# A change to a kernel

A Trainium2 kernel in raw Bass. Each change is traced through the code before it is run; then its result is given, and at the end why.

## The inputs

From the reference program:

~~~python
kernel_name = 'mk_seq_postln_d1_jaxref_r4_62a1d0'
~~~

The reference program's inputs, by name, type and shape:

~~~text
L0_attn_x: float32 [8, 512, 512]
L0_attn_in_proj_w: float32 [1536, 512]
L0_attn_in_proj_b: float32 [1536]
L0_attn_short_w: float32 [1536, 1, 3]
L0_attn_short_b: float32 [1536]
L0_attn_mlp_w0: float32 [64, 3]
L0_attn_mlp_b0: float32 [64]
L0_attn_sin_freq: float32 [1, 64]
L0_attn_mlp_w1: float32 [64, 64]
L0_attn_mlp_b1: float32 [64]
L0_attn_mlp_w2: float32 [64, 64]
L0_attn_mlp_b2: float32 [64]
L0_attn_mlp_w3: float32 [512, 64]
L0_attn_filter_bias: float32 [512]
L0_attn_out_proj_w: float32 [512, 512]
L0_attn_out_proj_b: float32 [512]
L0_ffn_wq_gate: int32 [1408, 512]
L0_ffn_s_gate: float32 [1408]
L0_ffn_wq_up: int32 [1408, 512]
L0_ffn_s_up: float32 [1408]
L0_ffn_wq_down: int32 [512, 1408]
L0_ffn_s_down: float32 [512]
~~~

## The kernel

This version passes the check below. Parts that the changes do not touch are left out, as marked.

~~~python
from contextlib import ExitStack
import concourse.bass as bass
from concourse import mybir
P = 128
NSEQ, L, D = 8, 512, 512
HID = 1408
TB = L // P
CB = D // P
HB = HID // P
TAPS = 3
ORDER = 64
HALVES = 2 * NSEQ
W = 2 * P
EPS = 1e-5
ZERO_POINT = 128.0
V, X1, X0 = 0, 1, 2
COLS = {V: 2, X1: 1, X0: 0}
MAGIC = 12582912.0
TWO_PI = 6.283185307179586
TWO_PI_HI = 6.28125
PI_BELOW = 3.1415925
LN1, LN2 = 0, 1
# ... lines 23 to 27 left out
ALU = mybir.AluOpType
ACT = mybir.ActivationFunctionType
NFLOAT, NCODE, CODE_SLOTS = 18, 35, 5
def unit(n, beat):
    m, q = (n - 4, HB - 2 + beat) if beat < 2 else (n - 3, beat - 2)
    return (m, q) if 0 <= m < HALVES else None
def before(m, q):
    return (m, q - 1) if q else (m - 1, HB - 1)
PAIRS_OF_BEAT = [[(0, 0)], [(0, 1), (0, 2)], [(0, 3)], [(1, 1)], [(1, 2)], [(1, 3)], [(2, 2)], [(2, 3)], [(3, 3)], [], []]
PROJECTION_OF_BEAT = {1: (0, V), 2: (0, X1), 3: (1, V), 4: (1, X1), 5: (0, X0), 6: (1, X0)}
INVERSE_OF_BEAT = {2: 0, 5: 1, 8: 2}
SPECTRUM_OF_BEAT = {0: (0, 1), 3: (2,), 6: (3,)}
def shared(n, beat):
    ips, out, steps = n < HALVES, 0 <= n - 2 < HALVES, []
    if beat == 0 and 0 <= n - 3 < HALVES:
        steps += [("x2t", n - 3, 0), ("x2t", n - 3, 1)]
    if beat in (6, 7) and out:
        steps += [("op", n - 2, beat - 6)]
    if beat in PROJECTION_OF_BEAT and ips:
        steps += [("ip", n, *PROJECTION_OF_BEAT[beat])]
    if beat in (7, 8) and ips:
# ... lines 49 to 51 left out
    if beat in INVERSE_OF_BEAT and 1 <= n <= HALVES:
        steps += [("iv", n - 1, INVERSE_OF_BEAT[beat])]
    if beat in (9, 10) and n > 0 and n % 2 == 1 and n + 1 < HALVES:
        steps += [("xt", (n + 1) // 2, 2 * (beat - 9) + b) for b in range(2)]
    return steps
READER = {"ip": "conv", "iv": "y", "op": "ln1", "tv": "vsplit", "xt": "xsplit", "x2t": "x2split"}
def readers(products):
    steps = []
    for kind, *at in products:
        steps += [(READER[kind], *at)]
        if kind == "ip" and at[2] == X1:
            steps += [("v1", at[0], at[1])]
    return steps
# ... lines 65 to 68 left out
    steps = []
# ... lines 70 to 113 left out
    if beat in (7, 8) and out:
# ... lines 115 to 117 left out
    if beat in (9, 10):
        steps += readers([p for p in shared(n, beat) if p[0] == "xt"])
    for i, ready in enumerate((1, 4, 7, 10)):
        if beat == ready and convs:
            steps += [("psplit", n - 1, i)]
    if beat == 10 and n % 2 == 1 and n + 3 < HALVES:
        steps += [("xload", (n + 3) // 2, tb) for tb in range(TB)]
    return steps
STAGE_OF_BEAT = {0: (2, 3), 1: (4, ), 2: (5, ), 3: (6, ), 4: (7, ), 5: (8, 9), 6: (10, 11), 7: (12, 13), 8: (14, ), 9: (15, ),
                 10: (16, 17)}
def setup_steps(n, beat):
    steps = []
    if n == 0:
        steps += {0: [("sin", 1)], 1: [("net", 2)], 2: [("sin", 2)] + [("kmm", d) for d in range(TB)]}.get(beat, [])
        steps += [("stage", k) for k in STAGE_OF_BEAT[beat]]
        steps += [("spec", beat - 3, r) for r in range(2)] if beat in (3, 4, 5, 6) else []
    first = {0: 2 * beat - 20, 1: 2 + (3 * beat + 1) // 2, 2: 19 + (3 * beat + 1) // 2}.get(n, NCODE)
    after = {0: 2 * beat - 18, 1: 2 + (3 * beat + 4) // 2, 2: 19 + (3 * beat + 4) // 2}.get(n, NCODE)
    return steps + [("code", k) for k in range(max(first, 0), min(after, NCODE))]
def program():
    steps = [("net", 0), ("xt", 0, 0), ("xt", 0, 1), ("xsplit", 0, 0), ("xsplit", 0, 1), ("xt", 0, 2), ("xt", 0, 3), ("stage", 0),
             ("sin", 0), ("xsplit", 0, 2), ("xsplit", 0, 3), ("net", 1), ("stage", 1), ("bias", )]
    for n in range(HALVES + 4):
        for beat in range(HB):
            steps += beat_steps(n, beat) + setup_steps(n, beat)
    return steps
def count(steps, *kinds):
    return {s: k for k, s in enumerate(s for s in steps if s[0] in kinds)}
def build(nc, x, win, wout, wg, wu, wd, fwd, shifted, inv, decay, z_pos, w0, w1, w2, w3, net_cols, fbias,
          conv_w, conv_cols, gate_cols, up_cols, down_row, out_row, identity, out):
    ctx = ExitStack()
    with ctx:
        def sb(name, shape, dt):
            return ctx.enter_context(nc.sbuf_tensor(name, shape, dt))
        def sem(name):
            return ctx.enter_context(nc.semaphore(name))
        steps = program()
        use = count(steps, "xt", "ip", "tv", "iv", "op", "x2t")
        convs = count(steps, "conv")
        made = count(steps, "mul", "ln2")
        temp = {s: k for k, s in enumerate(s for s in steps if s[0] == "ln2" or s[0] == "mul" and (s[2] or s[4]))}
        win_hi, win_lo = (sb(f"win_{n}", [P, CB, 3 * D], F32R) for n in ("hi", "lo"))
        wout_hi, wout_lo = (sb(f"wout_{n}", [P, CB, D], F32R) for n in ("hi", "lo"))
        wg_sb, wu_sb = (sb(f"w{n}_sb", [P, CB, HID], BF16) for n in "gu")
        wd_sb = sb("wd_sb", [P, 3, D], F32R)
        fwd_hi, fwd_lo = (sb(f"fwd_{n}", [P, 2 * P], F32R) for n in ("hi", "lo"))
        inv_parts = sb("inv_parts", [P, 2, 2, P], F32R)
# ... lines 165 to 167 left out
        out_bias = sb("out_bias", [P, D], F32)
# ... lines 169 to 172 left out
        net = sb("net", [ORDER, 4], F32)
# ... lines 174 to 178 left out
        cx0 = sb("cx0", [P, CB, L], F32)
        vT_hi, vT_lo = (sb(f"vT_{n}", [P, TB, W], F32R) for n in ("hi", "lo"))
        acc = sb("acc", [P, TB, 2, W], F32)
# ... lines 182 to 185 left out
        x2 = sb("x2", [P, TB, D], F32)
        x2T_hi, x2T_lo = (sb(f"x2T_{n}", [P, CB, L], F16) for n in ("hi", "lo"))
        hid = sb("hid", [P, 2, W], F32)
# ... lines 189 to 193 left out
        gate_up = [ctx.enter_context(nc.psum_tensor(f"gate_up{n}", [P, 2, W], F32)) for n in range(2)]
        down = [ctx.enter_context(nc.psum_tensor(f"down{n}", [P, D], F32)) for n in range(2)]
        spectrum = [ctx.enter_context(nc.psum_tensor(f"spectrum{n}", [P, 2, W], F32)) for n in range(2)]
        bank = [ctx.enter_context(nc.psum_tensor(f"bank{n}", [P, D], F32)) for n in range(2)]
        wd_scratch = nc.dram_tensor("wd_scratch", (HID, D), F32).ap()
        ident_in, consts_in, taps_in, late_in, decay_in = (sem(f"{n}_in") for n in ("ident", "consts", "taps", "late", "decay"))
        staged = [sem(f"staged{n}") for n in range(4)]
        code_in = [sem(f"code_in{n}") for n in range(CODE_SLOTS)]
        wd_saved = [sem(f"wd_saved{n}") for n in range(CODE_SLOTS)]
        wd_in = [sem(f"wd_in{n}") for n in range(3)]
        x_in = [sem(f"x_in{n}") for n in range(TB)]
        res_in = [sem(f"res_in{n}") for n in range(TB)]
        stored = [sem(f"stored{n}") for n in range(TB)]
        stage_hi, stage_used, code_done = sem("stage_hi"), sem("stage_used"), sem("code_done")
        bias_step, half_set, table_set = sem("bias_step"), sem("half_set"), sem("table_set")
        net_mm, net_step, net_sin = sem("net_mm"), sem("net_step"), sem("net_sin")
        k_mm, k_done, filt_mm, filt_done = sem("k_mm"), sem("k_done"), sem("filt_mm"), sem("filt_done")
        bank_ready, spectrum_ready = sem("bank_ready"), sem("spectrum_ready")
        gate_up_ready, down_done = sem("gate_up_ready"), sem("down_done")
        bank_read, made_done = sem("bank_read"), sem("made_done")
        temp_added = sem("temp_added")
        x_hi_done = sem("x_hi_done")
        tap2_done, tap1_done, v1_done = sem("tap2_done"), sem("tap1_done"), sem("v1_done")
        v_hi_done, acc_hi_done, acc_lo_done = sem("v_hi_done"), sem("acc_hi_done"), sem("acc_lo_done")
        y_step, z_hi_done, z_lo_done = sem("y_step"), sem("z_hi_done"), sem("z_lo_done")
        res_biased, x2_hi_done = sem("res_biased"), sem("x2_hi_done")
        silu_done, h_done, h_hi_done, h_lo_done = sem("silu_done"), sem("h_done"), sem("h_hi_done"), sem("h_lo_done")
        ln_stat, ln_mean, ln_var, ln_rstd, ln_shift, ln_done = (
            [sem(f"ln{w}_{n}") for w in (1, 2)] for n in ("stat", "mean", "var", "rstd", "shift", "done"))
        def f32(ap):
            return ap.bitcast(F32)
        def flat(ap):
            return ap.rearrange("p a b -> p (a b)")
        def rows(kb):
            return slice(kb * P, (kb + 1) * P)
# ... lines 229 to 240 left out
        def float_slot(k):
            src, hi, _ = floats[k]
            if len(src.shape) == 3:
                return x2[:, k % 4, :2 * src.shape[-1]].rearrange("p (a c) -> p a c", a=2)
            return x2[:, k % 4, :src.shape[-1]]
# ... lines 246 to 249 left out
                for kb in range(CB):
                    codes.append((src[rows(kb), a:b], b - a, dst[:, kb, a:b]))
            for j in range(a // P, b // P):
                down_code[j] = len(codes)
                codes.append((wd[rows(j), :], D, None))
        code_slots = [flat(x2T_lo[:, 0:2, :].bitcast(F32)), flat(x2T_lo[:, 2:4, :].bitcast(F32)),
                      flat(x2T_hi[:, 2:4, :].bitcast(F32)), x2[:, 2, :], x2[:, 3, :]]
        saves_before = [[sum(codes[c][2] is None for c in range(n, k, CODE_SLOTS)) for k in range(NCODE + 1)]
                        for n in range(CODE_SLOTS)]
        assert len(floats) == NFLOAT and len(codes) == NCODE
        gate_codes = {0: down_code[0], 4: down_code[4], 8: down_code[8]}
        small_w = flat(hid[:ORDER, :, :])[:, :3 * ORDER].rearrange("p (a b) -> p a b", a=3)
        fwd_shifted = x2T_hi[:, :, :].bitcast(F32)
        filter_k = acc[:, :, :, :].rearrange("p d r c -> p d (r c)")
        arg = flat(tmp[:ORDER, 0, :, :]).rearrange("p (a b) -> p a b", a=4)
        turns = flat(tmp[:ORDER, 1, :, :]).rearrange("p (a b) -> p a b", a=4)
        four = [flat(gate_up[0][:, :, :]), flat(gate_up[1][:, :, :]), down[0][:, :], down[1][:, :]]
        def temp_of(step):
            return tmp[:, temp[step] % 4, :, :]
        def z_of(n, i):
            if n % 2 == 0:
                return za_hi[:, :, rows(i)], za_lo[:, :, rows(i)]
            return zb_hi[:, i % 2, :, :], zb_lo[:, i % 2, :, :]
        def pair_block(m, b):
            return 2 * (m % 2) + b
        block = ctx.enter_context(nc.Block())
        @block.sync
        def _(sp):
            def load_x(s, tb):
                if s:
                    sp.wait_ge(bank_ready, use["xt", s - 1, tb] + 1)
                row = (s * TB + tb) * P
                sp.dma_start(xstage[:, tb, :], x[row:row + P, :]).then_inc(x_in[tb], 16)
            def load_float(k):
                if k >= 4:
                    sp.wait_ge(stage_used, k - 3)
                sp.dma_start(float_slot(k), floats[k][0]).then_inc(staged[k % 4], 16)
            def load_code(k):
                src, cols, _ = codes[k]
                n = k % CODE_SLOTS
                if k < CODE_SLOTS and n >= 3:
                    sp.wait_ge(stage_used, NFLOAT)
                elif k >= CODE_SLOTS and codes[k - CODE_SLOTS][2] is None:
                    sp.wait_ge(wd_saved[n], 16 * saves_before[n][k])
                elif k >= CODE_SLOTS:
                    sp.wait_ge(code_done, k - CODE_SLOTS + 1)
                sp.dma_start(code_slots[n][:, :cols].bitcast(I32), src).then_inc(code_in[n], 16)
            def save_down(k):
                j = next(j for j, c in down_code.items() if c == k)
                sp.wait_ge(code_done, k + 1)
                sp.dma_start(wd_scratch[rows(j), :], code_slots[k % CODE_SLOTS]).then_inc(wd_saved[k % CODE_SLOTS], 16)
            def load_down(index):
                j, n = index % HB, index % 3
                if index < HB:
                    slot = down_code[j] % CODE_SLOTS
                    sp.wait_ge(wd_saved[slot], 16 * saves_before[slot][down_code[j] + 1])
                if index >= 3:
                    sp.wait_ge(down_done, index - 2)
                sp.dma_start(f32(wd_sb[:, n, :]), wd_scratch[rows(j), :]).then_inc(wd_in[n], 16)
            for tb in range(TB):
                load_x(0, tb)
            for k in range(4):
                load_float(k)
            for d in range(TB):
                sp.dma_start(filter_k[:, d, :], decay[rows(d), :]).then_inc(decay_in, 16)
            sp.dma_start(flat(tmp[:1, 2, :, :]), fbias).then_inc(decay_in, 16)
            sp.dma_start(fwd_shifted[:, 0, :], fwd).then_inc(decay_in, 16)
            sp.dma_start(fwd_shifted[:, 1, :], shifted).then_inc(decay_in, 16)
            sp.dma_start(gate_scale[:, :], gate_cols).then_inc(late_in, 16)
            sp.dma_start(up_scale[:, :], up_cols).then_inc(late_in, 16)
            for k in range(4, 10):
                load_float(k)
            for k in range(3):
                load_code(k)
            for k in range(10, NFLOAT):
                load_float(k)
            sp.wait_ge(k_mm, TB)
            sp.dma_start(down_scale[:, :], down_row).then_inc(late_in, 16)
            sp.dma_start(out_bias[:, :], out_row).then_inc(late_in, 16)
            for tb in range(TB):
                load_x(1, tb)
            load_code(3)
            load_code(4)
            for kind, *at in steps:
                if kind == "xload":
                    load_x(*at)
                elif kind == "code":
                    k, = at
                    if codes[k][2] is None:
                        save_down(k)
                    if k and k - 1 + CODE_SLOTS < NCODE:
                        load_code(k - 1 + CODE_SLOTS)
                elif kind == "wdload":
                    m, q = at
                    index = HB * m + q
                    for n in ((0, 1, 2) if index == 0 else (index + 2,)):
                        if n < HB * HALVES:
                            load_down(n)
                elif kind == "store":
                    m, b = at
                    tb = pair_block(m, b)
                    sp.wait_ge(ln_done[LN2], 2 * m + b + 1)
                    row = (m // 2 * TB + tb) * P
                    sp.dma_start(out[row:row + P, :], x2[:, tb, :]).then_inc(stored[tb], 16)
                elif kind == "resid":
                    m, b = at
                    tb = pair_block(m, b)
                    if m >= 2:
                        sp.wait_ge(stored[tb], 16 * (m // 2))
                    elif m == 1:
                        sp.wait_ge(code_done, NCODE)
                        for n in (3, 4):
                            sp.wait_ge(wd_saved[n], 16 * saves_before[n][NCODE])
                    row = (m // 2 * TB + tb) * P
                    sp.dma_start(x2[:, tb, :], x[row:row + P, :]).then_inc(res_in[tb], 16)
            for tb in range(TB):
                sp.wait_ge(stored[tb], 16 * NSEQ)
        @block.scalar
        def _(act):
            A = nc.scalar.activation
            act.dma_start(ident[:, :], identity).then_inc(ident_in, 16)
            act.dma_start(down_scale[:3, :], z_pos).then_inc(consts_in, 16)
            act.dma_start(small_w[:3, 0, :], w0).then_inc(consts_in, 16)
            act.dma_start(net[:, :], net_cols).then_inc(consts_in, 16)
            act.dma_start(small_w[:, 1, :], w1).then_inc(consts_in, 16)
            act.dma_start(small_w[:, 2, :], w2).then_inc(consts_in, 16)
            act.dma_start(out_bias[:ORDER, :], w3).then_inc(consts_in, 16)
            act.dma_start(taps[:, :, :], conv_w).then_inc(taps_in, 16)
            act.dma_start(in_out_bias[:, :, :], conv_cols).then_inc(taps_in, 16)
            act.wait_ge(half_set, 1)
            A(shift[:, 0, :], minus_half[:, :], ACT.Sin).then_inc(table_set, 1)
            for kind, *at in steps:
                if kind == "stage":
# ... lines 383 to 385 left out
                elif kind == "sin":
                    layer, = at
                    act.wait_ge(net_step, 6 * (layer + 1))
                    A(arg, arg, ACT.Sin).then_inc(net_sin, 1)
                elif kind == "spec":
                    d, r = at
                    act.wait_ge(filt_mm, 2 * d + r + 1)
                    A(filt[:, d, r, :], four[(2 * d + r) % 4], ACT.Copy).then_inc(filt_done, 1)
                elif kind == "code":
                    k, = at
                    _, cols, dst = codes[k]
                    slot = code_slots[k % CODE_SLOTS][:, :cols]
                    act.wait_ge(code_in[k % CODE_SLOTS], 16 * (k // CODE_SLOTS) + 16)
                    A(slot if dst is None else dst, slot.bitcast(I32), ACT.Copy, bias=-ZERO_POINT).then_inc(code_done, 1)
                elif kind == "xsplit":
                    s, tb = at
# ... lines 402 to 405 left out
                elif kind == "conv":
                    n, c, t = at
                    q = COLS[t] * CB + 2 * (n % 2) + c
                    k = use["ip", n, c, t]
                    act.wait_ge(bank_ready, k + 1)
                    if t == V and n > 0:
                        act.wait_ge(bank_ready, use["tv", n - 1, 1] + 1)
                    elif t == X1:
                        act.wait_ge(v1_done, 2 * n + c)
                    elif t == X0 and n >= 2:
                        act.wait_ge(z_lo_done, TB * (n - 1))
                    if n == 0 and c == 0:
                        act.wait_ge(bias_step, 6)
                    dst = (cv[:, c, :], cx1[:, :], cx0[:, 2 * (n % 2) + c, :])[t]
                    for a, b in ((0, 1), (1, 2), (2, L)):
                        last = A(dst[:, a:b], bank[k % 2][:, a:b], ACT.Identity, scale=taps[:, q, 2:3],
                                 bias=conv_bias[:, min(a, 2), q:q + 1])
                    last.then_inc(tap2_done, 1)
                elif kind == "vsplit":
                    n, jp = at
                    k = use["tv", n, jp]
                    act.wait_ge(bank_ready, k + 1)
                    if n > 0:
                        act.wait_ge(spectrum_ready, TB * (n - 1) + 2 * jp + 2)
                    A(flat(vT_hi[:, 2 * jp:2 * jp + 2, :]), bank[k % 2][:, :], ACT.Copy).then_inc(v_hi_done, 1)
                elif kind == "psplit":
                    n, i = at
                    act.wait_ge(temp_added, temp["mul", n, i, i, 1] + 1)
                    if 4 * n + i >= 2:
                        act.wait_ge(bank_ready, use["iv", n - (i < 2), (i + 2) % 4] + 1)
                    A(acc_hi[:, i % 2, :, :], acc[:, i, :, :], ACT.Copy).then_inc(acc_hi_done, 1)
                elif kind == "z":
                    n, i = at
                    act.wait_ge(y_step, 2 * (TB * n + i) + 2)
# ... lines 440 to 444 left out
                    elif h == 1 and s > 0:
                        act.wait_ge(bank_ready, use["op", 2 * s - 1, i] + 1)
                    A(z_of(n, i)[0], cx0[:, 2 * h:2 * h + 2, rows(i)], ACT.Copy).then_inc(z_hi_done, 1)
                elif kind == "norm":
                    w, m = at
                    act.wait_ge(ln_shift[w], m + 1)
                    for b in range(2):
                        tb = pair_block(m, b)
                        A(x2[:, tb, :], x2[:, tb, :], ACT.Identity, scale=rstd[:, w, b:b + 1],
                          bias=shift[:, w, b:b + 1]).then_inc(ln_done[w], 1)
                elif kind == "x2split":
                    m, b = at
                    k = use["x2t", m, b]
                    act.wait_ge(bank_ready, k + 1)
                    if m >= 2:
                        act.wait_ge(gate_up_ready, HB * (m - 1))
                    elif m == 0:
                        act.wait_ge(wd_saved[2], 16 * saves_before[2][NCODE])
                    src = bank[k % 2][:, :].rearrange("p (c t) -> p c t", c=CB)
                    A(x2T_hi[:, :, rows(pair_block(m, b))], src, ACT.Copy).then_inc(x2_hi_done, 1)
                elif kind == "silu":
                    m, q = at
                    k = HB * m + q
                    act.wait_ge(gate_up_ready, k + 1)
                    if k == 0:
                        act.wait_ge(late_in, 64)
                    if k >= 2:
                        act.wait_ge(h_lo_done, k - 1)
                    A(hid[:, k % 2, :], gate_up[k % 2][:, 0, :], ACT.Silu, scale=gate_scale[:, q:q + 1]).then_inc(silu_done, 1)
                elif kind == "hhi":
                    m, q = at
                    k = HB * m + q
                    act.wait_ge(h_done, k + 1)
                    if k >= 2:
                        act.wait_ge(down_done, k - 1)
                    A(hid_hi[:, k % 2, :], hid[:, k % 2, :], ACT.Copy).then_inc(h_hi_done, 1)
        @block.gpsimd
        def _(pool):
            G = nc.gpsimd
            G.memset(minus_half[:, :], -0.5).then_inc(half_set, 1)
            for kind, *at in steps:
                if kind == "stage":
                    k, = at
                    pool.wait_ge(stage_hi, k + 1)
                    _, hi, lo = floats[k]
                    G.tensor_tensor(lo, float_slot(k), f32(hi), ALU.subtract).then_inc(stage_used, 1)
                elif kind == "v1":
                    n, c = at
                    pool.wait_ge(bank_read, use["ip", n, c, X1] + 1)
                    G.tensor_tensor(cv[:, c, :], cv[:, c, :], cx1[:, :], ALU.mult).then_inc(v1_done, 1)
                elif kind == "acc":
                    n, j, i, part = at
                    first, second = ("mul", n, j, i, 0), ("mul", n, j, i, 1)
                    if part == 0 and j:
                        pool.wait_ge(made_done, made[first] + 1)
                        pool.wait_ge(temp_added, temp["mul", n, j - 1, i, 1] + 1)
                        G.tensor_tensor(acc[:, i, :, :], acc[:, i, :, :], temp_of(first), ALU.add).then_inc(temp_added, 1)
                    elif part:
                        pool.wait_ge(made_done, made[second] + 1)
                        if j:
                            pool.wait_ge(temp_added, temp[first] + 1)
                        t = temp_of(second)
                        G.tensor_tensor(acc[:, i, 0, :], acc[:, i, 0, :], t[:, 1, :], ALU.subtract)
                        G.tensor_tensor(acc[:, i, 1, :], acc[:, i, 1, :], t[:, 0, :], ALU.add).then_inc(temp_added, 1)
                elif kind == "psplit":
                    n, i = at
# ... lines 511 to 530 left out
                    G.tensor_tensor(x2[:, tb, :], x2[:, tb, :], flat(temp_of(("ln2", m, b))), ALU.add).then_inc(temp_added, 1)
# ... lines 532 to 537 left out
        def _(dve):
            Vv = nc.vector
            TT, STT, TS = Vv.tensor_tensor, Vv.scalar_tensor_tensor, Vv.tensor_scalar
            for kind, *at in steps:
                if kind == "bias":
                    dve.wait_ge(taps_in, 32)
                    done = 0
                    for row, tap, base in ((0, 2, in_out_bias[:, 1, :]), (1, 1, conv_bias[:, 0, :]), (2, 0, conv_bias[:, 1, :])):
                        TT(conv_bias[:, row, :], in_out_bias[:, 0, :], taps[:, :, tap], ALU.mult).then_inc(bias_step, 1)
                        dve.wait_ge(bias_step, done + 1)
                        TT(conv_bias[:, row, :], conv_bias[:, row, :], base, ALU.add).then_inc(bias_step, 1)
                        dve.wait_ge(bias_step, done + 2)
                        done += 2
                elif kind == "net":
                    layer, = at
                    step = 6 * layer
                    if layer == 0:
                        dve.wait_ge(consts_in, 96)
                    dve.wait_ge(net_mm, layer + 1)
                    src = four[0][:ORDER, :].rearrange("p (a b) -> p a b", a=4)
                    TS(arg, src, net[:, layer:layer + 1], net[:, 3:4], ALU.add, ALU.mult).then_inc(net_step, 1)
                    dve.wait_ge(net_step, step + 1)
                    TS(turns, arg, 1.0 / TWO_PI, MAGIC, ALU.mult, ALU.add).then_inc(net_step, 1)
                    dve.wait_ge(net_step, step + 2)
                    TS(turns, turns, -MAGIC, None, ALU.add).then_inc(net_step, 1)
                    dve.wait_ge(net_step, step + 3)
                    STT(out=arg, in0=turns, scalar=-TWO_PI_HI, in1=arg, op0=ALU.mult, op1=ALU.add).then_inc(net_step, 1)
                    dve.wait_ge(net_step, step + 4)
                    STT(out=arg, in0=turns, scalar=TWO_PI_HI - TWO_PI, in1=arg, op0=ALU.mult, op1=ALU.add).then_inc(net_step, 1)
                    dve.wait_ge(net_step, step + 5)
                    TS(arg, arg, PI_BELOW, -PI_BELOW, ALU.min, ALU.max).then_inc(net_step, 1)
                elif kind == "kmm":
                    d, = at
# ... lines 571 to 583 left out
                elif kind == "conv":
# ... lines 585 to 591 left out
                    STT(out=dst[:, 1:], in0=src[:, :L - 1], scalar=taps[:, q, 1:2], in1=dst[:, 1:],
                        op0=ALU.mult, op1=ALU.add).then_inc(tap1_done, 1)
                    dve.wait_ge(tap1_done, number + 1)
                    STT(out=dst[:, 2:], in0=src[:, :L - 2], scalar=taps[:, q, 0:1], in1=dst[:, 2:],
                        op0=ALU.mult, op1=ALU.add).then_inc(bank_read, 1)
                elif kind == "vsplit":
                    n, jp = at
                    k = use["tv", n, jp]
                    dve.wait_ge(v_hi_done, 2 * n + jp + 1)
                    TT(flat(vT_lo[:, 2 * jp:2 * jp + 2, :]), bank[k % 2][:, :], f32(flat(vT_hi[:, 2 * jp:2 * jp + 2, :])),
                       ALU.subtract).then_inc(bank_read, 1)
                elif kind == "mul":
                    n, j, i, part = at
                    h = n % 2
                    dve.wait_ge(spectrum_ready, TB * n + j + 1)
                    if n == 0:
                        dve.wait_ge(filt_done, 2 * TB)
                    step = ("mul", *at)
                    if step not in temp:
                        if n:
                            dve.wait_ge(acc_lo_done, TB * (n - 1) + i + 1)
                        dst = acc[:, i, :, :]
                    else:
                        if temp[step] >= 4:
                            dve.wait_ge(temp_added, temp[step] - 3)
                        dst = temp_of(step)
                    k_part = filt[:, i - j, part:part + 1, h * W:(h + 1) * W].to_broadcast([P, 2, W])
                    TT(dst, spectrum[j % 2][:, :, :], k_part, ALU.mult).then_inc(made_done, 1)
                elif kind == "y":
                    n, i = at
                    h = n % 2
                    k = use["iv", n, i]
                    dve.wait_ge(bank_ready, k + 1)
                    dve.wait_ge(bank_read, use["ip", n, 1, X0] + 1)
                    number = TB * n + i
                    y = cx0[:, 2 * h:2 * h + 2, rows(i)]
                    sums = bank[k % 2][:, :].rearrange("p (c l t) -> p c l t", c=2, l=2)
                    TT(y_low[:, :, :], sums[:, :, 1, :], y, ALU.mult).then_inc(y_step, 1)
                    dve.wait_ge(y_step, 2 * number + 1)
                    TT(y, sums[:, :, 0, :], y, ALU.mult).then_inc(bank_read, 1)
                    dve.wait_ge(bank_read, k + 1)
                    TT(y, y, y_low[:, :, :], ALU.add).then_inc(y_step, 1)
                elif kind == "ln1":
                    m, b = at
# ... lines 636 to 686 left out
                elif kind == "hlo":
                    m, q = at
                    k = HB * m + q
                    dve.wait_ge(h_hi_done, k + 1)
                    TT(hid_lo[:, k % 2, :], hid[:, k % 2, :], f32(hid_hi[:, k % 2, :]), ALU.subtract).then_inc(h_lo_done, 1)
        @block.tensor
        def _(pe):
            mm = nc.tensor.matmul
            def three(out_ap, terms):
                last, n = None, len(terms)
                for k, (ah, al, bh, bl) in enumerate(terms):
                    mm(out_ap, ah, bh, start=k == 0, stop=False)
                    mm(out_ap, ah, bl, start=False, stop=False)
                    last = mm(out_ap, al, bh, start=False, stop=k == n - 1)
                return last
            def free_bank(k):
                if k >= 2:
                    pe.wait_ge(bank_read, k - 1)
                return bank[k % 2]
            for kind, *at in steps:
                if kind == "net":
                    layer, = at
                    pe.wait_ge(net_sin, layer) if layer else pe.wait_ge(consts_in, 96)
                    rhs = down_scale[:3, :] if layer == 0 else flat(arg)
                    lhsT = small_w[:3, 0, :] if layer == 0 else small_w[:, layer, :]
                    mm(four[0][:ORDER, :], lhsT, rhs, start=True, stop=True).then_inc(net_mm, 1)
                elif kind == "kmm":
                    d, = at
                    if d == 0:
                        pe.wait_ge(net_sin, 3)
                    mm(four[d], arg[:, d, :], out_bias[:ORDER, :], start=True, stop=True).then_inc(k_mm, 1)
                elif kind == "spec":
                    d, r = at
                    if d == 0:
                        pe.wait_ge(k_done, TB + 1)
                        pe.wait_ge(decay_in, 16 * (TB + 3))
                    if 2 * d + r >= 4:
                        pe.wait_ge(filt_done, 2 * d + r - 3)
                    dst, cs = four[(2 * d + r) % 4], rows(r)
                    last = mm(dst, fwd_shifted[:, 0, cs], filter_k[:, d, :], start=True, stop=d == 0)
                    if d:
                        last = mm(dst, fwd_shifted[:, 1, cs], filter_k[:, d - 1, :], start=False, stop=True)
                    last.then_inc(filt_mm, 1)
                elif kind == "ip":
                    n, c, t = at
# ... lines 732 to 751 left out
                elif kind == "tv":
                    n, jp = at
                    k = use["tv", n, jp]
                    dst = free_bank(k)
                    pe.wait_ge(v1_done, 2 * n + 2)
                    for j in range(2):
                        for c in range(2):
                            last = nc.tensor.transpose(dst[:, (2 * j + c) * P:(2 * j + c + 1) * P], cv[:, c, rows(2 * jp + j)],
                                                       ident[:, :])
                    last.then_inc(bank_ready, 1)
                elif kind == "fw":
                    n, j = at
                    k = TB * n + j
                    pe.wait_ge(bank_read, use["tv", n, j // 2] + 1)
                    if k >= 2:
                        pe.wait_ge(made_done, made["mul", n - (j < 2), (j + 2) % 4, 3, 1] + 1)
                    elif k == 0:
                        pe.wait_ge(filt_done, 2 * TB)
                        pe.wait_ge(stage_used, 7)
                    for r in range(2):
                        last = three(spectrum[k % 2][:, r, :], [(fwd_hi[:, rows(r)], fwd_lo[:, rows(r)], vT_hi[:, j, :],
                                                                 vT_lo[:, j, :])])
                    last.then_inc(spectrum_ready, 1)
                elif kind == "iv":
                    n, i = at
                    k = use["iv", n, i]
                    dst = free_bank(k)
                    pe.wait_ge(acc_lo_done, TB * n + i + 1)
                    if k == use["iv", 0, 0]:
                        pe.wait_ge(stage_used, 14)
                    for c in range(2):
                        both, high = dst[:, c * W:(c + 1) * W], dst[:, c * W:c * W + P]
# ... lines 784 to 840 left out
    cos, sin = np.cos(angle), np.sin(angle)
# ... lines 842 to 855 left out
    def columns(v, n):
        return v.reshape(n, P).T
# ... lines 858 to 870 left out
ORDER_OF_ARGUMENTS = ["x", "win", "wout", "wg", "wu", "wd", "fwd", "shifted", "inv", "decay", "z_pos", "w0", "w1", "w2",
                      "w3", "net_cols", "fbias", "conv_w", "conv_cols", "gate_cols", "up_cols", "down_row", "out_row",
                      "identity"]
def kernel(**inputs):
    import concourse.bacc as _bacc
    from concourse import mybir as _mybir
    from concourse.bass_utils import run_bass_kernel_spmd as _run
    arrays = {**shape_constants(), **layouts(inputs)}
    nc = _bacc.Bacc("TRN2", target_bir_lowering=False, num_devices=1, dynamic_dma_scratch_size=1024)
    args = [nc.dram_tensor(f"in_{n}", arrays[n].shape, _mybir.dt.from_np(arrays[n].dtype), kind="ExternalInput").ap()
            for n in ORDER_OF_ARGUMENTS]
    out = nc.dram_tensor("out", (NSEQ * L, D), _mybir.dt.float32, kind="ExternalOutput").ap()
    build(nc, *args, out)
    r = _run(nc, [{f"in_{n}": arrays[n] for n in ORDER_OF_ARGUMENTS}], core_ids=[0])
    return r.results[0]["out"].reshape(NSEQ, L, D)
~~~

## The check

Each version is built for the chip and then run in the instruction-level simulator with its race detector on. The run must end, and the outputs must be finite and agree with the reference within bounds. A version can fail by a data race, a semaphore race, a deadlock, NaN or inf, wrong values, a read of memory that it has not written, or a refusal by the build. The simulator fills memory that was never written with NaN and refuses most reads of bytes that still belong to an earlier tile.

## Change 1, to the kernel above

~~~diff
--- before.py
+++ after.py
@@ -123,20 +123,24 @@
     if beat == 10 and n % 2 == 1 and n + 3 < HALVES:
         steps += [("xload", (n + 3) // 2, tb) for tb in range(TB)]
     return steps
-STAGE_OF_BEAT = {0: (2, 3), 1: (4, ), 2: (5, ), 3: (6, ), 4: (7, ), 5: (8, 9), 6: (10, 11), 7: (12, 13), 8: (14, ), 9: (15, ),
-                 10: (16, 17)}
+STAGE_OF_BEAT = {0: (2, 3), 1: (4, 5, 6), 2: (7, 8), 3: (9, 10), 4: (11, 12), 5: (13, 14), 6: (15, ), 7: (16, ), 8: (17, )}
+SPEC_OF_BEAT = {(0, 7): (0, 0), (0, 8): (0, 1), (0, 9): (1, 0), (0, 10): (1, 1)}
 def setup_steps(n, beat):
     steps = []
     if n == 0:
-        steps += {0: [("sin", 1)], 1: [("net", 2)], 2: [("sin", 2)] + [("kmm", d) for d in range(TB)]}.get(beat, [])
-        steps += [("stage", k) for k in STAGE_OF_BEAT[beat]]
-        steps += [("spec", beat - 3, r) for r in range(2)] if beat in (3, 4, 5, 6) else []
-    first = {0: 2 * beat - 20, 1: 2 + (3 * beat + 1) // 2, 2: 19 + (3 * beat + 1) // 2}.get(n, NCODE)
-    after = {0: 2 * beat - 18, 1: 2 + (3 * beat + 4) // 2, 2: 19 + (3 * beat + 4) // 2}.get(n, NCODE)
+        steps += {1: [("sin", 0), ("net", 1)], 2: [("sin", 1)], 3: [("net", 2)], 4: [("sin", 2)],
+                  5: [("kmm", d) for d in range(TB)]}.get(beat, [])
+        steps += [("stage", k) for k in STAGE_OF_BEAT.get(beat, ())]
+    if n == 0 and beat >= 7:
+        steps += [("spec", *SPEC_OF_BEAT[n, beat])]
+    if n == 1 and beat < 2:
+        steps += [("spec", beat + 2, r) for r in range(2)]
+    first, after = ((beat - 5, beat - 4), (6 + (3 * beat) // 2, 6 + (3 * beat + 3) // 2),
+                    (22 + (3 * beat) // 2, 22 + (3 * beat + 3) // 2))[n] if n < 3 else (NCODE, NCODE)
     return steps + [("code", k) for k in range(max(first, 0), min(after, NCODE))]
 def program():
-    steps = [("net", 0), ("xt", 0, 0), ("xt", 0, 1), ("xsplit", 0, 0), ("xsplit", 0, 1), ("xt", 0, 2), ("xt", 0, 3), ("stage", 0),
-             ("sin", 0), ("xsplit", 0, 2), ("xsplit", 0, 3), ("net", 1), ("stage", 1), ("bias", )]
+    steps = [("xt", 0, 0), ("xt", 0, 1), ("xsplit", 0, 0), ("xsplit", 0, 1), ("stage", 0), ("stage", 1), ("xt", 0, 2),
+             ("xt", 0, 3), ("xsplit", 0, 2), ("xsplit", 0, 3), ("net", 0), ("bias", )]
     for n in range(HALVES + 4):
         for beat in range(HB):
             steps += beat_steps(n, beat) + setup_steps(n, beat)
@@ -155,7 +159,9 @@
         use = count(steps, "xt", "ip", "tv", "iv", "op", "x2t")
         convs = count(steps, "conv")
         made = count(steps, "mul", "ln2")
-        temp = {s: k for k, s in enumerate(s for s in steps if s[0] == "ln2" or s[0] == "mul" and (s[2] or s[4]))}
+        own = count([s for s in steps if s[0] == "mul" and s[1] < 2 and s[3] == TB - 1 and (s[2] or s[4])], "mul")
+        temp = {s: k for k, s in enumerate(s for s in steps if s[0] == "ln2" or s[0] == "mul" and (s[2] or s[4])
+                                           and s not in own)}
         win_hi, win_lo = (sb(f"win_{n}", [P, CB, 3 * D], F32R) for n in ("hi", "lo"))
         wout_hi, wout_lo = (sb(f"wout_{n}", [P, CB, D], F32R) for n in ("hi", "lo"))
         wg_sb, wu_sb = (sb(f"w{n}_sb", [P, CB, HID], BF16) for n in "gu")
@@ -197,6 +203,7 @@
         bank = [ctx.enter_context(nc.psum_tensor(f"bank{n}", [P, D], F32)) for n in range(2)]
         wd_scratch = nc.dram_tensor("wd_scratch", (HID, D), F32).ap()
         ident_in, consts_in, taps_in, late_in, decay_in = (sem(f"{n}_in") for n in ("ident", "consts", "taps", "late", "decay"))
+        w3_in = sem("w3_in")
         staged = [sem(f"staged{n}") for n in range(4)]
         code_in = [sem(f"code_in{n}") for n in range(CODE_SLOTS)]
         wd_saved = [sem(f"wd_saved{n}") for n in range(CODE_SLOTS)]
@@ -211,7 +218,7 @@
         bank_ready, spectrum_ready = sem("bank_ready"), sem("spectrum_ready")
         gate_up_ready, down_done = sem("gate_up_ready"), sem("down_done")
         bank_read, made_done = sem("bank_read"), sem("made_done")
-        temp_added = sem("temp_added")
+        temp_added, own_added = sem("temp_added"), sem("own_added")
         x_hi_done = sem("x_hi_done")
         tap2_done, tap1_done, v1_done = sem("tap2_done"), sem("tap1_done"), sem("v1_done")
         v_hi_done, acc_hi_done, acc_lo_done = sem("v_hi_done"), sem("acc_hi_done"), sem("acc_lo_done")
@@ -253,18 +260,20 @@
                 down_code[j] = len(codes)
                 codes.append((wd[rows(j), :], D, None))
         code_slots = [flat(x2T_lo[:, 0:2, :].bitcast(F32)), flat(x2T_lo[:, 2:4, :].bitcast(F32)),
-                      flat(x2T_hi[:, 2:4, :].bitcast(F32)), x2[:, 2, :], x2[:, 3, :]]
+                      flat(x2T_hi[:, 2:4, :].bitcast(F32)), flat(hid[:, :, :]), flat(x2T_hi[:, 0:2, :].bitcast(F32))]
         saves_before = [[sum(codes[c][2] is None for c in range(n, k, CODE_SLOTS)) for k in range(NCODE + 1)]
                         for n in range(CODE_SLOTS)]
         assert len(floats) == NFLOAT and len(codes) == NCODE
         gate_codes = {0: down_code[0], 4: down_code[4], 8: down_code[8]}
         small_w = flat(hid[:ORDER, :, :])[:, :3 * ORDER].rearrange("p (a b) -> p a b", a=3)
-        fwd_shifted = x2T_hi[:, :, :].bitcast(F32)
+        fwd_shifted = cx0[:, 3, :].rearrange("p (a b) -> p a b", a=2)
         filter_k = acc[:, :, :, :].rearrange("p d r c -> p d (r c)")
         arg = flat(tmp[:ORDER, 0, :, :]).rearrange("p (a b) -> p a b", a=4)
         turns = flat(tmp[:ORDER, 1, :, :]).rearrange("p (a b) -> p a b", a=4)
         four = [flat(gate_up[0][:, :, :]), flat(gate_up[1][:, :, :]), down[0][:, :], down[1][:, :]]
         def temp_of(step):
+            if step in own:
+                return x2[:, 2 + own[step] % 2, :].rearrange("p (r c) -> p r c", r=2)
             return tmp[:, temp[step] % 4, :, :]
         def z_of(n, i):
             if n % 2 == 0:
@@ -287,8 +296,8 @@
             def load_code(k):
                 src, cols, _ = codes[k]
                 n = k % CODE_SLOTS
-                if k < CODE_SLOTS and n >= 3:
-                    sp.wait_ge(stage_used, NFLOAT)
+                if k == 3:
+                    sp.wait_ge(net_mm, 3)
                 elif k >= CODE_SLOTS and codes[k - CODE_SLOTS][2] is None:
                     sp.wait_ge(wd_saved[n], 16 * saves_before[n][k])
                 elif k >= CODE_SLOTS:
@@ -317,19 +326,17 @@
             sp.dma_start(fwd_shifted[:, 1, :], shifted).then_inc(decay_in, 16)
             sp.dma_start(gate_scale[:, :], gate_cols).then_inc(late_in, 16)
             sp.dma_start(up_scale[:, :], up_cols).then_inc(late_in, 16)
-            for k in range(4, 10):
-                load_float(k)
             for k in range(3):
                 load_code(k)
-            for k in range(10, NFLOAT):
+            for k in range(4, NFLOAT):
                 load_float(k)
+            load_code(3)
+            load_code(4)
             sp.wait_ge(k_mm, TB)
             sp.dma_start(down_scale[:, :], down_row).then_inc(late_in, 16)
             sp.dma_start(out_bias[:, :], out_row).then_inc(late_in, 16)
             for tb in range(TB):
                 load_x(1, tb)
-            load_code(3)
-            load_code(4)
             for kind, *at in steps:
                 if kind == "xload":
                     load_x(*at)
@@ -357,9 +364,9 @@
                     if m >= 2:
                         sp.wait_ge(stored[tb], 16 * (m // 2))
                     elif m == 1:
-                        sp.wait_ge(code_done, NCODE)
-                        for n in (3, 4):
-                            sp.wait_ge(wd_saved[n], 16 * saves_before[n][NCODE])
+                        sp.wait_ge(own_added, len(own))
+                    else:
+                        sp.wait_ge(stage_used, NFLOAT)
                     row = (m // 2 * TB + tb) * P
                     sp.dma_start(x2[:, tb, :], x[row:row + P, :]).then_inc(res_in[tb], 16)
             for tb in range(TB):
@@ -373,7 +380,7 @@
             act.dma_start(net[:, :], net_cols).then_inc(consts_in, 16)
             act.dma_start(small_w[:, 1, :], w1).then_inc(consts_in, 16)
             act.dma_start(small_w[:, 2, :], w2).then_inc(consts_in, 16)
-            act.dma_start(out_bias[:ORDER, :], w3).then_inc(consts_in, 16)
+            act.dma_start(out_bias[:ORDER, :], w3).then_inc(w3_in, 16)
             act.dma_start(taps[:, :, :], conv_w).then_inc(taps_in, 16)
             act.dma_start(in_out_bias[:, :, :], conv_cols).then_inc(taps_in, 16)
             act.wait_ge(half_set, 1)
@@ -412,6 +419,8 @@
                         act.wait_ge(bank_ready, use["tv", n - 1, 1] + 1)
                     elif t == X1:
                         act.wait_ge(v1_done, 2 * n + c)
+                    elif t == X0 and n == 1:
+                        act.wait_ge(filt_mm, 2 * TB)
                     elif t == X0 and n >= 2:
                         act.wait_ge(z_lo_done, TB * (n - 1))
                     if n == 0 and c == 0:
@@ -430,7 +439,11 @@
                     A(flat(vT_hi[:, 2 * jp:2 * jp + 2, :]), bank[k % 2][:, :], ACT.Copy).then_inc(v_hi_done, 1)
                 elif kind == "psplit":
                     n, i = at
-                    act.wait_ge(temp_added, temp["mul", n, i, i, 1] + 1)
+                    last = ("mul", n, i, i, 1)
+                    if last in own:
+                        act.wait_ge(own_added, own[last] + 1)
+                    else:
+                        act.wait_ge(temp_added, temp[last] + 1)
                     if 4 * n + i >= 2:
                         act.wait_ge(bank_ready, use["iv", n - (i < 2), (i + 2) % 4] + 1)
                     A(acc_hi[:, i % 2, :, :], acc[:, i, :, :], ACT.Copy).then_inc(acc_hi_done, 1)
@@ -459,7 +472,8 @@
                     if m >= 2:
                         act.wait_ge(gate_up_ready, HB * (m - 1))
                     elif m == 0:
-                        act.wait_ge(wd_saved[2], 16 * saves_before[2][NCODE])
+                        for n in (2, 4):
+                            act.wait_ge(wd_saved[n], 16 * saves_before[n][NCODE])
                     src = bank[k % 2][:, :].rearrange("p (c t) -> p c t", c=CB)
                     A(x2T_hi[:, :, rows(pair_block(m, b))], src, ACT.Copy).then_inc(x2_hi_done, 1)
                 elif kind == "silu":
@@ -468,6 +482,7 @@
                     act.wait_ge(gate_up_ready, k + 1)
                     if k == 0:
                         act.wait_ge(late_in, 64)
+                        act.wait_ge(wd_saved[3], 16 * saves_before[3][NCODE])
                     if k >= 2:
                         act.wait_ge(h_lo_done, k - 1)
                     A(hid[:, k % 2, :], gate_up[k % 2][:, 0, :], ACT.Silu, scale=gate_scale[:, q:q + 1]).then_inc(silu_done, 1)
@@ -495,6 +510,8 @@
                 elif kind == "acc":
                     n, j, i, part = at
                     first, second = ("mul", n, j, i, 0), ("mul", n, j, i, 1)
+                    if second in own:
+                        continue
                     if part == 0 and j:
                         pool.wait_ge(made_done, made[first] + 1)
                         pool.wait_ge(temp_added, temp["mul", n, j - 1, i, 1] + 1)
@@ -552,7 +569,7 @@
                     layer, = at
                     step = 6 * layer
                     if layer == 0:
-                        dve.wait_ge(consts_in, 96)
+                        dve.wait_ge(consts_in, 80)
                     dve.wait_ge(net_mm, layer + 1)
                     src = four[0][:ORDER, :].rearrange("p (a b) -> p a b", a=4)
                     TS(arg, src, net[:, layer:layer + 1], net[:, 3:4], ALU.add, ALU.mult).then_inc(net_step, 1)
@@ -604,10 +621,16 @@
                     n, j, i, part = at
                     h = n % 2
                     dve.wait_ge(spectrum_ready, TB * n + j + 1)
-                    if n == 0:
-                        dve.wait_ge(filt_done, 2 * TB)
+                    if n == 0 and part == 0 and j == 0:
+                        dve.wait_ge(filt_done, 2 * min(i + 2, TB))
                     step = ("mul", *at)
-                    if step not in temp:
+                    if step in own:
+                        if own[step] >= 2:
+                            dve.wait_ge(own_added, own[step] - 1)
+                        else:
+                            dve.wait_ge(stage_used, NFLOAT)
+                        dst = temp_of(step)
+                    elif step not in temp:
                         if n:
                             dve.wait_ge(acc_lo_done, TB * (n - 1) + i + 1)
                         dst = acc[:, i, :, :]
@@ -617,6 +640,15 @@
                         dst = temp_of(step)
                     k_part = filt[:, i - j, part:part + 1, h * W:(h + 1) * W].to_broadcast([P, 2, W])
                     TT(dst, spectrum[j % 2][:, :, :], k_part, ALU.mult).then_inc(made_done, 1)
+                    if step in own:
+                        dve.wait_ge(made_done, made[step] + 1)
+                        if own[step]:
+                            dve.wait_ge(own_added, own[step])
+                        if part == 0:
+                            TT(acc[:, i, :, :], acc[:, i, :, :], dst, ALU.add).then_inc(own_added, 1)
+                        else:
+                            TT(acc[:, i, 0, :], acc[:, i, 0, :], dst[:, 1, :], ALU.subtract)
+                            TT(acc[:, i, 1, :], acc[:, i, 1, :], dst[:, 0, :], ALU.add).then_inc(own_added, 1)
                 elif kind == "y":
                     n, i = at
                     h = n % 2
@@ -706,7 +738,7 @@
             for kind, *at in steps:
                 if kind == "net":
                     layer, = at
-                    pe.wait_ge(net_sin, layer) if layer else pe.wait_ge(consts_in, 96)
+                    pe.wait_ge(net_sin, layer) if layer else pe.wait_ge(consts_in, 80)
                     rhs = down_scale[:3, :] if layer == 0 else flat(arg)
                     lhsT = small_w[:3, 0, :] if layer == 0 else small_w[:, layer, :]
                     mm(four[0][:ORDER, :], lhsT, rhs, start=True, stop=True).then_inc(net_mm, 1)
@@ -714,6 +746,7 @@
                     d, = at
                     if d == 0:
                         pe.wait_ge(net_sin, 3)
+                        pe.wait_ge(w3_in, 16)
                     mm(four[d], arg[:, d, :], out_bias[:ORDER, :], start=True, stop=True).then_inc(k_mm, 1)
                 elif kind == "spec":
                     d, r = at
@@ -766,7 +799,6 @@
                     if k >= 2:
                         pe.wait_ge(made_done, made["mul", n - (j < 2), (j + 2) % 4, 3, 1] + 1)
                     elif k == 0:
-                        pe.wait_ge(filt_done, 2 * TB)
                         pe.wait_ge(stage_used, 7)
                     for r in range(2):
                         last = three(spectrum[k % 2][:, r, :], [(fwd_hi[:, rows(r)], fwd_lo[:, rows(r)], vT_hi[:, j, :],
~~~

### Trace

1. Hunks in order:
- Setup tables: `STAGE_OF_BEAT` pulls stages forward; sines, nets, `kmm` and `spec` move later; codes are respaced.
- `program()`: `("net", 0)` goes last but for bias.
- `own`/`temp`: muls with n<2, i=3 leave `tmp` and use x2[:,2] and x2[:,3], with semaphore `own_added`.
- `w3_in` splits from `consts_in` (96 to 80).
- Code slots 3 and 4 become `hid` and x2T_hi[:,0:2]; `fwd_shifted` becomes cx0[:,3].
- SP: load order, waits on `net_mm`, `own_added`, `stage_used`.
- ACT: waits in X0 conv, psplit, x2split, silu.
- Pool: skips own steps.
- DVE: smaller `filt_done` waits, adds own products itself.
- PE: `filt_done` removed from fw; `w3_in` added.

2. Constants. Consts DMAs are z_pos, w0, net, w1, w2: 5*16=80, exactly the new wait, so no partial count can satisfy it. w3 is read only by `kmm`, whose d==0 waits `w3_in` 16. SP overwrites out_bias after `k_mm` 4. Closed for both.

3. Code counts. n=0: beat 5 gives code 0, beat 10 gives code 5. n=1: beat 0 gives 6, beat 1 gives 7 and 8, beat 10 gives 21. n=2: beat 0 gives 22, beat 8 gives 34, later beats are clipped at 35. No gap or repeat. `load_code(5)` is issued at SP step code 1 (beat 6) and waits `code_done` 1, produced at beat 5; it is used at beat 10.

4. Slot 3 = `hid`, sharing bytes with `small_w`. The first load waits `net_mm` 3, after all three nets read it; PE had waited for all constant loads, so write after write is covered too. The first later user is silu k=0. With 35 codes in groups of 12, 12 and 11, down rows are 8-11, 20-23, 32-34 (the group sizes follow from HID and `gate_codes`). Slot 3 holds 3, 8, 13, 18, 23, 28, 33; its last is a down row, so `wd_saved[3]` at 48 closes its reads. `hid` holds 512 fp32, equal to D.

5. Slot 4 = x2T_hi[:,0:2] in fp32: 2*512*2 bytes = 512 words. `load_code(4)` has no wait; does anything still live there? `fwd_shifted` has moved, and x2split m=0 is the first other writer. That now waits `wd_saved` of 2 and 4, whose last codes (32, 34) are down rows. Nothing is left open.

6. `fwd_shifted` in cx0[:,3]: [P,2,256] fp32, the old matmul shape and dtype. spec waits `decay_in` 16*7. The first overwriter is conv (1,1,X0), as 2*(1%2)+1=3; n=0 writes 0 and 1. The new branch waits `filt_mm` 8. The producers spec(3,r) sit at n=1 beat 1, the X0 projections at beats 5 and 6, so the wait is both sufficient and reachable.

7. acc doubles as `filter_k`. Does mul n=0 overwrite a row still needed? acc[:,0] is last read by spec d=1: the wait is `filt_done` 4. acc[:,1]: spec d=2, wait 6. acc[:,2] and acc[:,3]: wait 8. The needed filt[:,i] is covered by 2*(i+1). For j>0, filt[i-j] was already waited for by the j=0 trip of the same queue. `tmp` (arg, fbias) is free, since `filt_done` 4 follows `k_done` 5.

8. Is that wait a deadlock? At n=1 beat 1 DVE may stop at mul(0,0,2,0) for `filt_done` 8, while spec(3,r) comes after the beat's steps. PE in beat 1 has ip(1,0,V), use 12, waiting `bank_read` 11 (tv(0,0), which fw(0,0) in beat 0 already needs). `SPECTRUM_OF_BEAT` puts fw 2 at beat 3, so PE does not wait for mul(0,0,3,1) here. ACT in beat 1 has psplit(0,0), needing only mul(0,0,0,1). spec(3,0) on PE needs `filt_done` 3 and spec(3,1) needs 4, both met. The inner order of `beat_steps` is partly left out, but no printed wait forms a cycle.

9. Removed fw wait. fw writes spectrum banks, separate from `four`, and reads fwd parts under `stage_used` 7. It also once ordered PE after ACT's reads of gate_up/down. Those banks are reused at n=3; before then PE's fw(0,2) waits for mul(0,0,3,1), and DVE had waited `filt_done` 8. The ordering is still there transitively.

10. Own products. Sequence 0 is (0,0,3,1), in x2[:,2]; 1 is (0,1,3,0), in x2[:,3]. Both wait `stage_used` 18, freeing the float slots. Sequence 2 waits `own_added` 1, so sequence 0 has been consumed; a middle t waits t-1, the last of 14 (13) waits 12. The product is read after its own `made_done`; that also covers the initial acc product by (n,0,3,0). Each later add waits `own_added` t, covering the previous acc write. The uncounted subtract precedes the counted add on the strict FIFO Vector queue and touches a different half. All operands are SBUF, except spectrum, one PSUM input: legal.

11. Removed temps. Pool skips when `second in own`, for both parts of i=3, n<2, so `temp_added` still counts exactly `temp`. Its lookups for j-1 keep the same i<3, so no missing key. psplit picks `own_added` own+1 for i=3. The next acc[:,3] writer waits `acc_lo_done`. The pool half of psplit is left out and not changed.

12. x2 residuals. m=0 uses blocks 0 and 1 after `stage_used` 18. m=1 waits `own_added` 14. Could SP stall there too early? The old wait included the save of code 34, issued only at n=2 beat 10, so resid(1) is placed beyond it; the last own mul is at n=2 beat 8.

13. Startup. Stages by beat 1 reach 6, where the old order had 4; every beat is at or ahead. Float 17 waits `stage_used` 14, from stage 13 at beat 5; `load_code(3)` waits for the net at beat 3. sin(0) waits net 0 in the prelude, net(1) follows sin(0), kmm at beat 5 follows sin(2) at beat 4, and spec at beat 7 follows `k_done` 5. No circular wait appears. The ip waits are left out, but more stages now precede each sine than before.

14. Weighing: every reused buffer has a wait that covers its last reader. The riskiest access is mul n=0 writing acc over `filter_k` while spec still runs, closed by `dve.wait_ge(filt_done, 2 * min(i + 2, TB))`. The residual risk lies in left-out step order. The forecast is a pass.

Verdict before the run: it passes the check (chance of passing: 86 in 100).

### Result

The version passed the check.

## Why change 1 passed

A near version deadlocked:

~~~text
DeadlockException: Deadlock detected!
simulate(): machine quiescent with 35 timeline(s) still parked — deadlock:
  core 0 I-122: parked on SemWait { wait: SyncWait { sync_type: semaphore, id: 137, ant_name: Some("code_done"), wait_mode: sem_ge_imm, wait_value: Some(5), wait_reg: None }, receive_overhead_ns: 0 }
  core 0 I-3179: parked on SemWait { wait: SyncWait { sync_type: semaphore, id: 153, ant_name: Some("made_done"), wait_mode: sem_ge_imm, wait_value: Some(2), wait_reg: None }, receive_overhead_ns: 35 }
[cut]
~~~

From that version to this one:

~~~diff
--- before.py
+++ after.py
@@ -267,5 +267,5 @@
         gate_codes = {0: down_code[0], 4: down_code[4], 8: down_code[8]}
         small_w = flat(hid[:ORDER, :, :])[:, :3 * ORDER].rearrange("p (a b) -> p a b", a=3)
-        fwd_shifted = x2T_hi[:, :, :].bitcast(F32)
+        fwd_shifted = cx0[:, 3, :].rearrange("p (a b) -> p a b", a=2)
         filter_k = acc[:, :, :, :].rearrange("p d r c -> p d (r c)")
         arg = flat(tmp[:ORDER, 0, :, :]).rearrange("p (a b) -> p a b", a=4)
@@ -299,6 +299,4 @@
                 if k == 3:
                     sp.wait_ge(net_mm, 3)
-                elif k == 4:
-                    sp.wait_ge(filt_mm, 2 * TB)
                 elif k >= CODE_SLOTS and codes[k - CODE_SLOTS][2] is None:
                     sp.wait_ge(wd_saved[n], 16 * saves_before[n][k])
@@ -334,4 +332,5 @@
                 load_float(k)
             load_code(3)
+            load_code(4)
             sp.wait_ge(k_mm, TB)
             sp.dma_start(down_scale[:, :], down_row).then_inc(late_in, 16)
@@ -348,6 +347,4 @@
                     if k and k - 1 + CODE_SLOTS < NCODE:
                         load_code(k - 1 + CODE_SLOTS)
-                elif kind == "spec" and at == [TB - 1, 1]:
-                    load_code(4)
                 elif kind == "wdload":
                     m, q = at
@@ -423,4 +420,6 @@
                     elif t == X1:
                         act.wait_ge(v1_done, 2 * n + c)
+                    elif t == X0 and n == 1:
+                        act.wait_ge(filt_mm, 2 * TB)
                     elif t == X0 and n >= 2:
                         act.wait_ge(z_lo_done, TB * (n - 1))
~~~

It holds because `load_code(4)` stands before SP's step loop and needs no wait. `fwd_shifted` now lives in `cx0[:, 3, :]`, so slot 4 has no earlier reader. The new overwriter, conv (1,1,X0), is held by `act.wait_ge(filt_mm, 2 * TB)`.

The near version kept `fwd_shifted` in `x2T_hi`, over slot 4. It therefore issued load 4 only at step spec (3,1), n=1 beat 1, behind `filt_mm` 8.

On SP, code 5 stands earlier, at n=0 beat 10. It runs `load_code(9)`, which waits `code_done` 9-5+1 = 5. The fifth `code_done` is ACT's code 4 (beat 9), which waits `code_in[4]`, filled by load 4, later on the same SP queue. I-122, parked on `code_done` 5, is very likely that SP wait.

ACT parked at code 4 never reaches spec (1,1) at beat 10. `filt_done` stays at 3, and mul (0,0,0,0) wants 4. I-3179 on `made_done` 2 is likely Pool's acc behind it.

The deciding rule comes from the code: a load must precede, in its issuing queue, every wait that needs its consumer. In the original kernel load 4 also stood before the loop.

On a chip. No chip run of this version is shown, and a pass in the simulator leaves that open.

The trace in hindsight. The forecast was right. Steps 5 and 6 decided it: they closed the wait-free slot 4 load and the new home of `fwd_shifted`. Step 3 took only `load_code(5)` against `code_done` 1. No step ran `load_code(9)` against `code_done` 5, the wait on which the near version hung, and step 14 ranked another access as riskiest. Steps 8, 12 and 13 rested partly on the left-out `beat_steps` order or the ip waits; the pass settles these doubts for the simulator.

To carry over. When a load into a recycled slot is moved within an issuing queue, or given a new wait, list the queue's other waits, above all the next load into the same slot, and check that none standing before it waits on the consumer of that very load.
